# A change to a kernel

A Trainium2 kernel in raw Bass. Each change is traced through the code before it is run; then its result is given, and at the end why.

## The inputs

From the reference program:

~~~python
kernel_name = 'mk_adaln_d1_jaxref_r4_22f9aa'
~~~

The reference program's inputs, by name, type and shape:

~~~text
L0_attn_x: float32 [2, 1024, 512]
L0_attn_Wq: float32 [512, 512]
L0_attn_Wk: float32 [32, 512]
L0_attn_Wv: float32 [32, 512]
L0_attn_Wo: float32 [512, 512]
L0_attn_w_pre: float32 [512]
L0_attn_w_qn: float32 [32]
L0_attn_w_kn: float32 [32]
L0_ffn_router_weight: float32 [64, 512]
L0_ffn_e_bias: float32 [64]
L0_ffn_w_gate: float32 [64, 512, 176]
L0_ffn_w_up: float32 [64, 512, 176]
L0_ffn_w_down: float32 [64, 176, 512]
L0_ffn_sh_gate: float32 [512, 176]
L0_ffn_sh_up: float32 [512, 176]
L0_ffn_sh_down: float32 [176, 512]
L0_c: float32 [2, 512]
L0_wmod: float32 [512, 3072]
~~~

## The kernel

This version passes the check below. Parts that the changes do not touch are left out, as marked.

~~~python
import concourse.bass as bass
from concourse import mybir
from contextlib import ExitStack
B, S, D = 2, 1024, 512
H, HD = 16, 32
P = 128
NTOK = B * S
TPB = S // P
NT = NTOK // P
CH = 512
TPC = CH // P
QC = S // CH
KC = D // P
GH = 4
NG = H // GH
E, EI, TOPK, GROUPS, TOPG = 64, 176, 8, 8, 4
CAP = 2 * 1024 * TOPK // E
HALVES = CAP // P
NSLOT = E * CAP
ROUTED_SCALE = 2.5
LN_EPS, RMS_EPS = 1e-5, 1e-6
EXTRA = CAP
IA = 112
IB = EI - IA
IBP = 96
NSH = NTOK // CAP
UNITS_B = sum(NG * 2 * TPC * (qc + 1) for qc in range(QC))
PVS_B = UNITS_B // 2
C_ID = 0
C_COS = P
C_SIN = C_COS + TPB * HD
C_EROW = C_SIN + TPB * HD
C_TRI = C_EROW + E
C_TRASH = C_TRI + GROUPS * GROUPS
NCONST = C_TRASH + TPB * TOPK
def build_program(nc, x, c_t, wmod, wq_t, wkv_t, wo_t, w_pre, w_qn, w_kn, router_t, e_bias,
                  gate_up, w_down, sh_gate_up, sh_down, consts, masks, tokids, slot_init, out):
    f32, f32r, bf16, i32 = mybir.dt.float32, mybir.dt.float32r, mybir.dt.bfloat16, mybir.dt.int32
    ALU, ACT, AX = mybir.AluOpType, mybir.ActivationFunctionType, mybir.AxisListType
    ds = bass.ds
    h2_dram = nc.dram_tensor("h2_dram", [NTOK + EXTRA, D], f32).ap()
    acc_dram = nc.dram_tensor("acc_dram", [NTOK + EXTRA, D], f32).ap()
    slot_dram = nc.dram_tensor("slot_dram", [NSLOT + TPB * TOPK * P, 2], i32).ap()
    ctx = ExitStack()
    with ctx:
        def sem(name):
            return ctx.enter_context(nc.semaphore(name))
        def sb(where, name, shape, dt=f32):
            return where.enter_context(nc.sbuf_tensor(name, shape, dt))
# ... lines 50 to 54 left out
        gb = sb(ctx, "gb", [P, B, D])
# ... lines 56 to 99 left out
        RG = TPB * GROUPS
# ... lines 101 to 127 left out
        key8 = sb(rout, "key8", [P, TPB, TOPK])
# ... lines 129 to 155 left out
        att.close()
        moe = ExitStack()
        sh_gu = sb(moe, "sh_gu", [P, KC, 2 * EI])
        sh_da = sb(moe, "sh_da", [IA, D])
        sh_db = sb(moe, "sh_db", [IBP, D])
        xg = [sb(moe, f"xg{p}", [P, HALVES, D]) for p in range(2)]
        xgT = [sb(moe, f"xgT{p}", [P, KC, CAP]) for p in range(2)]
        gact_a = [sb(moe, f"gact_a{p}", [IA, CAP]) for p in range(2)]
        gact_b = [sb(moe, f"gact_b{p}", [IB, CAP]) for p in range(2)]
        hid_a = [sb(moe, f"hid_a{p}", [IA, CAP]) for p in range(2)]
        hid_b = [sb(moe, f"hid_b{p}", [IBP, CAP]) for p in range(2)]
        y = [sb(moe, f"y{p}", [P, HALVES, D]) for p in range(2)]
        e_gu = [sb(moe, f"e_gu{p}", [P, KC, 2 * EI]) for p in range(2)]
        e_da = [sb(moe, f"e_da{p}", [IA, D]) for p in range(2)]
        e_db = [sb(moe, f"e_db{p}", [IBP, D]) for p in range(2)]
        slots = sb(moe, "slots", [P, E * HALVES, 2], i32)
        from_ix = [sb(moe, f"from_ix{q}", [P, HALVES], i32) for q in range(4)]
        to_ix = [sb(moe, f"to_ix{q}", [P, HALVES], i32) for q in range(4)]
# ... lines 174 to 177 left out
        ps = ctx.enter_context(nc.psum_tensor("ps", [P, 8, 512], f32))
        def pair(n):
            return ps[:, 2 * n:2 * n + 2, :]
        o_tile = qh[:, :, :].rearrange("p (g j) d -> p g (j d)", j=GH)
# ... lines 182 to 194 left out
        s_sh_w = sem("s_sh_w")
        s_wu = [sem(f"s_wu{p}") for p in range(2)]
        s_wd = [sem(f"s_wd{p}") for p in range(2)]
# ... lines 198 to 205 left out
         s_max, s_nmax, s_st, s_qT) = (sem("s_" + n) for n in (
             "var", "rstd", "xn", "xT", "hT", "q", "qk", "rope", "ms", "rr", "parts", "pack", "packT", "mm",
             "max", "nmax", "st", "qT"))
        s_sc, s_exp, s_mask, s_pv, s_on, s_sq = (sem("s_" + n) for n in ("sc", "exp", "mask", "pv", "on", "sq"))
        (s_oss, s_oms, s_orstd, s_at, s_atd, s_var2, s_rstd2, s_h2, s_h2t, s_h2T, s_lg, s_ex, s_sel, s_pos,
         s_pay) = (sem("s_" + n) for n in (
             "oss", "oms", "orstd", "at", "atd", "var2", "rstd2", "h2", "h2t", "h2T", "lg", "ex", "sel", "pos",
             "pay"))
        s_T, s_xa, s_xd, s_gu, s_act, s_hid, s_dn, s_ya, s_yd = (sem("s_e" + n) for n in (
            "T", "xa", "xd", "gu", "act", "hid", "dn", "ya", "yd"))
        s_from, s_to, s_fin = sem("s_from"), sem("s_to"), sem("s_fin")
        s_ot = sem("s_ot")
        s_yfree = sem("s_yfree")
        s_step = sem("s_step")
        def hold(eng, semaphore, value):
            eng.wait_ge(semaphore, value)
            eng.sem_inc(s_step, 1)
        def xtile(t):
            return xres[:, ds(t, 1), :].rearrange("p a n -> p (a n)")
        def rows(b, tile):
            return tile[:, ds(b, 1), :].rearrange("p a n -> p (a n)")
        AT_PROJECT, AT_TURN, AT_LOGITS = 1, 5, 7
        STORED = (TPC + TPC // 2, TPC // 2)
        SLOTTED = 16 * TPB * TOPK
        block = ctx.enter_context(nc.Block())
        @block.sync
        def _(sp):
# ... lines 233 to 244 left out
            with sp.Fori(0, B) as b:
                with sp.Fori(0, TPC) as ii:
                    t = b * TPB + ii
                    sp.wait_ge(s_h2, t + 1)
                    sp.dma_start(h2_dram[ds(t * P, P), :], h2[:, 0, :]).then_inc(s_h2_out[0], 16)
                for ii in range(TPC):
                    t = b * TPB + (TPC + ii)
                    sp.wait_ge(s_h2, t + 1)
                    sp.dma_start(h2_dram[ds(t * P, P), :], h2[:, ii % 2, :]).then_inc(s_h2_out[ii % 2], 16)
            sp.wait_ge(s_lg, NT)
            sp.dma_start(sh_gu[:, :, :], sh_gate_up).then_inc(s_sh_w, 16)
            sp.dma_start(sh_da[:, :], sh_down[0:IA, :]).then_inc(s_sh_w, 16)
            sp.dma_start(sh_db[0:IB, :], sh_down[IA:EI, :]).then_inc(s_sh_w, 16)
            def load_up(e, p):
                sp.dma_start(e_gu[p][:, :, :], gate_up[ds(e, 1), :, :, :].rearrange("a p c n -> p (a c) n"))\
                  .then_inc(s_wu[p], 16)
            def load_down(e, p):
                sp.dma_start(e_da[p][:, :], w_down[ds(e, 1), 0:IA, :].rearrange("a i n -> (a i) n"))\
                  .then_inc(s_wd[p], 16)
                sp.dma_start(e_db[p][0:IB, :], w_down[ds(e, 1), IA:EI, :].rearrange("a i n -> (a i) n"))\
                  .then_inc(s_wd[p], 16)
            for p in range(2):
                sp.wait_ge(s_h2_out[p], 16 * B * STORED[p])
            with sp.Fori(0, NSH // 2) as i:
                for p in range(2):
                    n = i * 2 + p
                    sp.wait_ge(s_T, n + 1)
                    for h in range(HALVES):
                        sp.dma_start(xg[p][:, h, :], h2_dram[ds(n * CAP + h * P, P), :]).then_inc(s_xg[p], 16)
            for p in range(2):
                load_up(p, p)
                load_down(p, p)
            with sp.Fori(0, E // 2 - 1) as i:
                for p in range(2):
                    e = i * 2 + p
                    sp.wait_ge(s_gu, e + NSH + 3)
                    load_up(e + 2, p)
                    sp.wait_ge(s_dn, e + NSH + 3)
                    load_down(e + 2, p)
            sp.wait_ge(s_added, 16 * HALVES * E)
            av = acc_dram[0:NTOK, :].rearrange("(t p) n -> p t n", p=P)
            ov = out.rearrange("(t p) n -> p t n", p=P)
# ... lines 287 to 296 left out
        def _(pool):
            def inv_sqrt(dst, src, n):
                return pool.tensor_tensor(dst, src, mhalf[:, 0:n], ALU.pow)
            def fill_slots(ii):
                for j in range(TOPK):
                    pool.indirect_dma_start(
                        out=slot_dram, out_offset=bass.IndirectOffsetOnAxis(ap=idx8[:, ii, j:j + 1], axis=0),
                        in_=pay[:, ii, j, :], in_offset=None).then_inc(s_slot, 16)
# ... lines 305 to 308 left out
            def head_rms(b, i):
                hold(pool, s_ms, b * TPB + (i + 1))
                inv_sqrt(rr[:, :], ms[:, :], H + 1).then_inc(s_rr, 1)
            def tile_rstd(t, slot):
                hold(pool, s_var2, t + 1)
                inv_sqrt(rstd2[:, slot:slot + 1], ve2[:, slot:slot + 1], 1).then_inc(s_rstd2, 1)
# ... lines 315 to 330 left out
            def row_rms(b, qc):
                hold(pool, s_oms, b * QC + (qc + 1))
                inv_sqrt(orstd[:, qc, :], oms[:, :], TPC).then_inc(s_orstd, 1)
            with pool.Fori(0, B) as b:
# ... lines 335 to 348 left out
                for ii in range(TPC):
                    tile_rstd(b * TPB + (TPC + ii), ii % 2)
            pool.wait_ge(s_pay, B + 1)
            for i in range(TPB):
                fill_slots(i)
# ... lines 354 to 357 left out
            def gather(e, q):
                n = e + NSH
                hold(pool, s_T, n + 1)
                pool.tensor_copy(from_ix[q][:, :], slots[:, ds(e * HALVES, HALVES), 0]).then_inc(s_from, 1)
                hold(pool, s_from, e + 1)
                for h in range(HALVES):
                    pool.indirect_dma_start(
                        out=xg[q % 2][:, h, :], out_offset=None, in_=h2_dram,
                        in_offset=bass.IndirectOffsetOnAxis(ap=from_ix[q][:, h:h + 1], axis=0)).then_inc(s_eg[q % 2], 16)
            def add_rows(e, q):
                pool.tensor_copy(to_ix[q][:, :], slots[:, ds(e * HALVES, HALVES), 0]).then_inc(s_to, 1)
                hold(pool, s_to, e + 1)
                hold(pool, s_ya, e + NSH + 1)
                hold(pool, s_yd, e + NSH + 1)
                pool.wait_ge(s_added, e * (16 * HALVES))
                pool.sem_inc(s_yfree, 1)
                for h in range(HALVES):
                    pool.indirect_dma_start(
                        out=acc_dram, out_offset=bass.IndirectOffsetOnAxis(ap=to_ix[q][:, h:h + 1], axis=0),
                        in_=y[q % 2][:, h, :], in_offset=None, compute_op=ALU.add).then_inc(s_added, 16)
            gather(0, 0)
            gather(1, 1)
            gather(2, 2)
            with pool.Fori(0, E // 4 - 1) as i:
                for q in range(4):
                    gather(i * 4 + (q + 3), (q + 3) % 4)
                    add_rows(i * 4 + q, q)
            for q in range(4):
                e = E - 4 + q
                if q < 1:
                    gather(e + 3, q + 3)
                add_rows(e, q)
        @block.scalar
        def _(act):
            act.dma_start(con[:, :], consts).then_inc(s_small, 16)
# ... lines 393 to 404 left out
            def modulate(b, i):
                t = b * TPB + i
                hold(act, s_xT, t + 1)
                hold(act, s_q, b * TPB + max(i - 1, 0))
                for cc in range(KC):
                    last = act.activation(hT[:, i % 2, cc, :], ps[:, 6, cc * P:(cc + 1) * P], ACT.Identity,
                                          bias=mcol[:, 0, cc, ds(b, 1)], scale=mcol[:, 1, cc, ds(b, 1)])
                last.then_inc(s_hT, 1)
            def project(b, i):
                t = b * TPB + i
                hold(act, s_rope, t)
                hold(act, s_on, b * (QC * NG))
                act.wait_ge(s_q, t + 1)
                act.activation(qk[:, 0:H, :], ps[:, 4, :].rearrange("p (h d) -> p h d", d=HD), ACT.Copy)
                act.activation(qk[:, H, :], ps[:, 7, 0:HD], ACT.Copy)
                act.activation(v_sb[:, i, :], ps[:, 7, HD:2 * HD], ACT.Copy).then_inc(s_qk, 1)
            def pack(b, i):
                t = b * TPB + i
                act.wait_ge(s_pack, t + 1)
                act.activation(qpT[:, :, :], ps[:, 5, :].rearrange("p (g t) -> p g t", t=P), ACT.Copy)
                act.activation(kT[:, i * P:i * P + P], ps[:, 7, 0:P], ACT.Copy)
                for j in range(GH):
                    r = slice(HD * j, HD * j + HD)
                    last = act.activation(kpad[r, j, i * P:i * P + P], ps[r, 7, P:2 * P], ACT.Copy)
                last.then_inc(s_packT, 1)
            def stack(b, i):
                ii = i % TPC
                for q4 in range(NG):
                    act.wait_ge(s_st, (b * TPB + i) * NG + q4 + 1)
                    act.activation(qT[:, GH * q4:GH * q4 + GH, ii * P:ii * P + P],
                                   ps[:, 5 + 2 * (q4 % 2), :].rearrange("p (g t) -> p g t", t=P), ACT.Copy)\
                       .then_inc(s_qT, 1)
            act.wait_ge(s_modv, 1)
            act.sem_inc(s_exp, 2)
            def exponentials(b, qc):
                kts = TPC * (qc + 1)
                with act.Fori(0, NG) as g:
                    for kt in range(kts):
# ... lines 443 to 445 left out
                        for pr in range(2):
                            unit = b * UNITS_B + qc * (NG * 2 * TPC) + g * (2 * kts) + (2 * kt + pr)
                            act.wait_ge(s_sc, unit + 1)
                            act.activation(probs[:, kt % 2, 2 * pr:2 * pr + 2, off:CH],
                                           pair(pr)[:, :, off:CH], ACT.Exp).then_inc(s_exp, 1)
                        if qc == 1 and kt == AT_TURN + 1:
                            rows_T(b * TPB + g, 6, 0, b * TPB + g)
            def rows_T(t, bank, slot, routed):
                hold(act, s_lg, routed)
                act.wait_ge(s_h2t, t + 1)
                act.activation(h2T[:, slot, :, :], ps[:, bank, :].rearrange("p (c t) -> p c t", t=P), ACT.Copy)\
                   .then_inc(s_h2T, 1)
# ... lines 458 to 473 left out
                hold(act, s_lg, (b + 1) * TPB)
                act.activation(ex[:, :, :], ps[:, 7, :].rearrange("p (t e) -> p t e", e=E), ACT.Exp,
                               scale=-1.0).then_inc(s_ex, 1)
            def x_out(n, p):
                hold(act, s_gu, n + 1)
                act.wait_ge(s_T, n + 3)
                act.activation(xgT[p][:, 0:2, :], ps[:, 0, :].rearrange("p (c t) -> p c t", t=CAP), ACT.Copy)\
                   .then_inc(s_xa, 1)
            def gates(n, p):
                hold(act, s_hid, n + 1)
                act.wait_ge(s_gu, n + 3)
                act.activation(gact_a[p][:, :], ps[0:IA, 2 + p, 0:CAP], ACT.Silu)
                act.activation(gact_b[p][:, :], ps[0:IB, 4 + p, 0:CAP], ACT.Silu).then_inc(s_act, 1)
            x_out(0, 0)
            gates(0, 0)
            x_out(1, 1)
            with act.Fori(0, NSH // 2) as i:
                for p in range(2):
                    n = i * 2 + p
                    gates(n + 1, 1 - p)
                    x_out(n + 2, p)
            def weighted(e, p):
                hold(act, s_yfree, e)
                act.wait_ge(s_slots_in, 16)
                hold(act, s_dn, e + NSH + 3)
                act.activation(y[p][:, 0, :], ps[:, 6, :], ACT.Copy,
                               scale=slots[:, ds(e * HALVES, 1), 1].bitcast(f32)).then_inc(s_ya, 1)
            with act.Fori(0, E // 2 - 1) as i:
                for p in range(2):
                    gates(i * 2 + (p + NSH + 1), 1 - p)
                    x_out(i * 2 + (p + NSH + 2), p)
                    weighted(i * 2 + p, p)
            gates(E + NSH - 1, 1)
            for p in range(2):
                weighted(E - 2 + p, p)
        @block.tensor
        def _(pe):
# ... lines 511 to 532 left out
            def turn_x(b, i):
                t = b * TPB + i
                pe.wait_ge(s_hT, t)
                pe.wait_ge(s_xn, t + 1)
                for cc in range(KC):
                    last = pe.transpose(ps[:, 6, cc * P:(cc + 1) * P], xn[:, i % 2, cc * P:(cc + 1) * P], ident)
                last.then_inc(s_xT, 1)
            def project(b, i, step):
                t = b * TPB + i
                cc = step % KC
                if step == 0:
                    pe.wait_ge(s_hT, t + 1)
                if step < KC:
                    pe.matmul(ps[:, 4, :], hT[:, i % 2, cc, :], wq[:, cc, :], start=(cc == 0), stop=(cc == KC - 1))
                else:
                    last = pe.matmul(ps[:, 7, 0:2 * HD], hT[:, i % 2, cc, :], wkv[:, cc, :],
                                     start=(cc == 0), stop=(cc == KC - 1))
                    if step == 2 * KC - 1:
                        last.then_inc(s_q, 1)
            def pack(b, i):
                t = b * TPB + i
                pe.wait_ge(s_parts, t + 1)
                pe.wait_ge(s_qk, t + 1)
                pe.wait_ge(s_qT, t * NG)
                pe.transpose(ps[:, 7, 0:P], ks[:, :], ident)
                pe.transpose(ps[:, 7, P:2 * P], kh4[:, :, :].rearrange("p j d -> p (j d)"), ident)
                for g in range(NG):
                    last = pe.transpose(ps[:, 5, g * P:(g + 1) * P], qh[:, GH * g:GH * g + GH, :].rearrange("p j d -> p (j d)"), ident)
                last.then_inc(s_pack, 1)
# ... lines 562 to 579 left out
            def stack(b, i):
                t = b * TPB + i
                pe.wait_ge(s_nmax, t + 1)
                if i < TPB - 1:
                    pe.wait_ge(s_qk, t + 2)
                for q4 in range(NG):
                    if q4 >= 2:
                        pe.wait_ge(s_qT, t * NG + (q4 - 1))
                    for j in range(GH):
                        last = pe.transpose(ps[:, 5 + 2 * (q4 % 2), j * P:(j + 1) * P], qs[:, i % 2, GH * q4 + j, :], ident)
                    last.then_inc(s_st, 1)
# ... lines 591 to 593 left out
                def scores(g, kt):
                    off = max(0, kt - TPC * qc) * P
                    for pr in range(2):
                        unit = b * UNITS_B + qc * (NG * 2 * TPC) + g * (2 * kts) + (2 * kt + pr)
                        hold(pe, s_exp, unit + 1)
                        for jj in range(2):
                            last = pe.matmul(ps[:, 2 * pr + jj, off:CH], kT[:, kt * P:kt * P + P],
                                             qT[:, ds(g * GH + (2 * pr + jj), 1), off:CH], start=True, stop=True)
                        last.then_inc(s_sc, 1)
# ... lines 603 to 629 left out
            def square_sums(b, qc):
                pe.wait_ge(s_sq, b * (QC * NG) + (qc + 1) * NG)
                for ii in range(TPC):
                    last = pe.matmul(ps[:, 6 - 4 * qc, ii:ii + 1], osq[:, ii * P:ii * P + P], ones[:, 0:1],
                                     start=True, stop=True)
                last.then_inc(s_oss, 1)
            def out_project(rows_t, bank):
                for g in range(NG):
                    last = pe.matmul(ps[:, bank, :], rows_t[:, g, :], wo[:, g, :], start=(g == 0), stop=(g == NG - 1))
                last.then_inc(s_at, 1)
            def turn(t, bank, slot):
                pe.wait_ge(s_h2, t + 1)
                for cc in range(KC):
                    last = pe.transpose(ps[:, bank, cc * P:(cc + 1) * P], h2[:, slot, cc * P:(cc + 1) * P], ident)
                last.then_inc(s_h2t, 1)
            def logits(t, i, slot):
                pe.wait_ge(s_h2T, t + 1)
                for cc in range(KC):
                    last = pe.matmul(ps[:, 7, ds(i * E, E)], h2T[:, slot, cc, :], rw[:, cc, :],
                                     start=(cc == 0), stop=(cc == KC - 1))
                last.then_inc(s_lg, 1)
            def finish_chunk(b):
                def project_tile(ii):
                    if ii >= 2:
                        pe.wait_ge(s_atd, b * TPB + (TPC + ii - 1))
                    out_project(oT[:, 1, :, ii * P:ii * P + P], 4 + 2 * (ii % 2))
# ... lines 656 to 663 left out
            def count(b):
                pe.wait_ge(s_sel, b + 1)
                for i in range(TPB):
                    dst = ps[:, 7, i * E:(i + 1) * E]
                    pe.matmul(dst, ones_b[:, :], seen_b[:, :], start=True, stop=False)
                    for before in range(i):
                        pe.matmul(dst, ones_b[:, :], sel_b[:, before, :], start=False, stop=False)
                    last = pe.matmul(dst, upper_b[:, :], sel_b[:, i, :], start=False, stop=True)
                last.then_inc(s_pos, 1)
            with pe.Fori(0, B) as b:
                turn_x(b, 0)
                turn_x(b, 1)
                pe.wait_ge(s_pay, b + 1)
                for step in range(2 * KC):
                    project(b, 0, step)
# ... lines 679 to 693 left out
            pe.sem_inc(s_dn, 2)
            def turn_rows(n, p, arrived, loads):
                pe.wait_ge(s_xa, n)
                pe.wait_ge(s_xd, n)
                pe.wait_ge(arrived[p], loads * 32)
                for cc in range(KC):
                    for h in range(HALVES):
                        col = (cc % 2) * CAP + h * P
                        last = pe.transpose(ps[:, cc // 2, col:col + P], xg[p][:, h, cc * P:(cc + 1) * P], ident)
                last.then_inc(s_T, 1)
            def up(n, p, w):
                pe.wait_ge(s_xa, n + 1)
                pe.wait_ge(s_xd, n + 1)
                pe.wait_ge(s_hid, n + 1)
                for s, col in enumerate((0, IA + 2 * IB)):
                    for cc in range(KC):
                        pe.matmul(ps[0:IA, 2 + p, s * CAP:(s + 1) * CAP], w[:, cc, col:col + IA], xgT[p][:, cc, :],
                                  start=(cc == 0), stop=(cc == KC - 1))
                for cc in range(KC):
                    last = pe.matmul(ps[:, 4 + p, 0:CAP], w[:, cc, IA:IA + 2 * IB], xgT[p][:, cc, :],
                                     start=(cc == 0), stop=(cc == KC - 1))
                last.then_inc(s_gu, 1)
            def down(n, p, wa, wb):
                pe.wait_ge(s_hid, n + 3)
                pe.wait_ge(s_ya, n)
                pe.wait_ge(s_yd, n)
                for h in range(HALVES):
                    pe.matmul(ps[:, 6 + h, :], hid_a[p][:, h * P:(h + 1) * P], wa[:, :], start=True, stop=False)
                    last = pe.matmul(ps[:, 6 + h, :], hid_b[p][:, h * P:(h + 1) * P], wb[:, :], start=False, stop=True)
                last.then_inc(s_dn, 1)
            turn_rows(0, 0, s_xg, 1)
            pe.wait_ge(s_sh_w, 48)
            up(0, 0, sh_gu)
            turn_rows(1, 1, s_xg, 1)
            with pe.Fori(0, NSH // 2 - 1) as i:
                for p in range(2):
                    n = i * 2 + p
                    up(n + 1, 1 - p, sh_gu)
                    turn_rows(n + 2, p, s_xg, i + 2)
                    down(n, p, sh_da, sh_db)
            def expert_up(e, p, loads):
                pe.wait_ge(s_wu[p], loads * 16)
                up(e + NSH, p, e_gu[p])
            def expert_down(e, p, loads):
                pe.wait_ge(s_wd[p], loads * 32)
                down(e + NSH, p, e_da[p], e_db[p])
            up(NSH - 1, 1, sh_gu)
            turn_rows(NSH, 0, s_eg, 1)
            down(NSH - 2, 0, sh_da, sh_db)
            expert_up(0, 0, 1)
            turn_rows(NSH + 1, 1, s_eg, 1)
            down(NSH - 1, 1, sh_da, sh_db)
            with pe.Fori(0, E // 2 - 1) as i:
                for p in range(2):
                    e = i * 2 + p
                    expert_up(e + 1, 1 - p, i + (1 + p))
                    turn_rows(e + (NSH + 2), p, s_eg, i + 2)
                    expert_down(e, p, i + 1)
            expert_up(E - 1, 1, E // 2)
            for p in range(2):
                expert_down(E - 2 + p, p, E // 2)
        @block.vector
        def _(dve):
            dve.memset(qs[:, :, :, :], 0.0).then_inc(s_zero, 1)
# ... lines 758 to 778 left out
            dve.tensor_copy(mcol[:, 0, :, :], cols[:, 0, :, :])
            dve.tensor_scalar(mcol[:, 1, :, :], cols[:, 1, :, :], 1.0, None, ALU.add).then_inc(s_modv, 1)
            for n, dst in enumerate((ga, sbias, cscale, gb)):
                for b in range(B):
# ... lines 783 to 813 left out
            def normalise(b, i):
                dve.wait_ge(s_xT, b * TPB + max(i - 1, 0))
                t = b * TPB + i
                dve.tensor_scalar(xn[:, i % 2, :], xtile(t), mv[:, ds(t, 1), 0], rstd[:, ds(t, 1)],
                                  ALU.subtract, ALU.mult).then_inc(s_xn, 1)
# ... lines 819 to 895 left out
            def residual(b, qc, ii, bank, slot):
                t = b * TPB + (ii + qc * TPC)
                dve.wait_ge(s_orstd, b * QC + (qc + 1))
                dve.wait_ge(s_at, t + 1)
                dve.scalar_tensor_tensor(scratch[:, :], ps[:, bank, :], orstd[:, qc, ds(ii, 1)], rows(b, ga),
                                         ALU.mult, ALU.mult).then_inc(s_atd, 1)
                dve.drain()
                xt = xtile(t)
                dve.tensor_tensor(xt, xt, scratch[:, :], ALU.add)
                dve.drain()
                dve.bn_stats(st2[:, slot, :], xt)
                dve.drain()
                dve.bn_aggr(mv2[:, slot, :], st2[:, slot, :])
                dve.drain()
                dve.tensor_scalar(ve2[:, slot:slot + 1], mv2[:, slot, 1:2], LN_EPS, None, ALU.add).then_inc(s_var2, 1)
            def shift(b, qc, ii, slot):
                t = b * TPB + (ii + qc * TPC)
                row = h2[:, slot, :]
                dve.wait_ge(s_rstd2, t + 1)
                dve.wait_ge(s_h2_out[slot], (b * STORED[slot] + (ii if qc == 0 else TPC * (1 - slot) + ii // 2)) * 16)
                dve.wait_ge(s_h2t, b * TPB + (ii if qc == 0 else TPC + max(ii - 1, 0)))
                dve.tensor_scalar(row, xtile(t), mv2[:, slot, 0:1], rstd2[:, slot:slot + 1], ALU.subtract, ALU.mult)
                dve.drain()
                dve.tensor_tensor(row, row, rows(b, cscale), ALU.mult)
                dve.drain()
                dve.tensor_tensor(row, row, rows(b, sbias), ALU.add).then_inc(s_h2, 1)
            def route(b):
# ... lines 923 to 1015 left out
                dve.scalar_tensor_tensor(idx8[:, :, :], key8[:, :, :], -1.0, miss8[:, :, :], ALU.add, ALU.add)\
                   .then_inc(s_pay, 1)
            dve.wait_ge(s_rstd, 1)
            with dve.Fori(0, B) as b:
# ... lines 1020 to 1031 left out
                        residual(b, 1, ii + 1, 4 + 2 * ((ii + 1) % 2), (ii + 1) % 2)
                    shift(b, 1, ii, ii % 2)
                route(b)
            for p in range(2):
                dve.memset(hid_b[p][IB:IBP, :], 0.0)
                dve.memset(e_db[p][IB:IBP, :], 0.0)
            dve.memset(sh_db[IB:IBP, :], 0.0)
            dve.drain()
            dve.sem_inc(s_hid, 2)
            def x_out(n, p):
                dve.wait_ge(s_gu, n + 1)
                dve.wait_ge(s_T, n + 3)
                dve.tensor_copy(xgT[p][:, 2:4, :], ps[:, 1, :].rearrange("p (c t) -> p c t", t=CAP)).then_inc(s_xd, 1)
            def hidden(n, p):
                dve.wait_ge(s_dn, n + 1)
                dve.wait_ge(s_act, n + 1)
                dve.tensor_tensor(hid_a[p][:, :], gact_a[p][:, :], ps[0:IA, 2 + p, CAP:2 * CAP], ALU.mult)
                dve.tensor_tensor(hid_b[p][0:IB, :], gact_b[p][:, :], ps[IB:2 * IB, 4 + p, 0:CAP], ALU.mult)\
                   .then_inc(s_hid, 1)
            x_out(0, 0)
            hidden(0, 0)
            x_out(1, 1)
            with dve.Fori(0, NSH // 2) as i:
                for p in range(2):
                    n = i * 2 + p
                    hidden(n + 1, 1 - p)
                    x_out(n + 2, p)
                    dve.wait_ge(s_dn, n + 3)
                    for h, done in enumerate((s_ya, s_yd)):
                        dve.tensor_tensor(y[p][:, h, :], ps[:, 6 + h, :], rows(i // (NSH // 2 // B), gb), ALU.mult)\
                           .then_inc(done, 1)
                    dve.drain()
                    for h in range(HALVES):
                        xt = xtile(n * HALVES + h)
                        dve.tensor_tensor(xt, xt, y[p][:, h, :], ALU.add)
                    dve.drain()
            def weighted(e, p):
                dve.wait_ge(s_yfree, e)
                dve.wait_ge(s_dn, e + NSH + 3)
                dve.tensor_scalar(y[p][:, 1, :], ps[:, 7, :], slots[:, ds(e * HALVES + 1, 1), 1].bitcast(f32), None,
                                  ALU.mult).then_inc(s_yd, 1)
            dve.wait_ge(s_slots_in, 16)
            with dve.Fori(0, E // 2 - 1) as i:
                for p in range(2):
                    hidden(i * 2 + (p + NSH + 1), 1 - p)
                    x_out(i * 2 + (p + NSH + 2), p)
                    weighted(i * 2 + p, p)
            hidden(E + NSH - 1, 1)
            for p in range(2):
                weighted(E - 2 + p, p)
            for c in range(NT // TPC):
                dve.wait_ge(s_fin_in[c % 2], 16 * (c // 2 + 1))
# ... lines 1084 to 1086 left out
                xc = xres[:, TPC * c:TPC * c + TPC, :]
                dve.tensor_tensor(xc, xc, part, ALU.add).then_inc(s_fin, 1)
def shape_constants(np):
    p = np.arange(P)
# ... lines 1091 to 1109 left out
def kernel(**inputs):
# ... lines 1111 to 1140 left out
    args = [nc.dram_tensor(f"in_{n}", v.shape, mybir.dt.from_np(v.dtype), kind="ExternalInput").ap()
            for n, v in arrays.items()]
    out = nc.dram_tensor("out", (NTOK, D), mybir.dt.float32, kind="ExternalOutput").ap()
# ... lines 1144 to 1147 left out
~~~

## The check

Each version is built for the chip and then run in the instruction-level simulator with its race detector on. The run must end, and the outputs must be finite and agree with the reference within bounds. A version can fail by a data race, a semaphore race, a deadlock, NaN or inf, wrong values, a read of memory that it has not written, or a refusal by the build. The simulator fills memory that was never written with NaN and refuses most reads of bytes that still belong to an earlier tile.

## Change 1, to the kernel above

~~~diff
--- before.py
+++ after.py
@@ -22,7 +22,6 @@
 EXTRA = CAP
 IA = 112
 IB = EI - IA
-IBP = 96
 NSH = NTOK // CAP
 UNITS_B = sum(NG * 2 * TPC * (qc + 1) for qc in range(QC))
 PVS_B = UNITS_B // 2
@@ -156,18 +155,26 @@
         att.close()
         moe = ExitStack()
         sh_gu = sb(moe, "sh_gu", [P, KC, 2 * EI])
-        sh_da = sb(moe, "sh_da", [IA, D])
-        sh_db = sb(moe, "sh_db", [IBP, D])
+        sh_d = sb(moe, "sh_d", [IA, 2, D])
         xg = [sb(moe, f"xg{p}", [P, HALVES, D]) for p in range(2)]
-        xgT = [sb(moe, f"xgT{p}", [P, KC, CAP]) for p in range(2)]
+        x_hi = [sb(moe, f"x_hi{p}", [P, KC, CAP], f32r) for p in range(2)]
+        x_lo = [sb(moe, f"x_lo{p}", [P, KC, CAP], f32r) for p in range(2)]
+        sh_gu_hi = sb(moe, "sh_gu_hi", [P, KC, 2 * EI], f32r)
+        sh_gu_lo = sb(moe, "sh_gu_lo", [P, KC, 2 * EI], f32r)
+        sh_d_hi = sb(moe, "sh_d_hi", [IA, 2, D], f32r)
+        sh_d_lo = sb(moe, "sh_d_lo", [IA, 2, D], f32r)
         gact_a = [sb(moe, f"gact_a{p}", [IA, CAP]) for p in range(2)]
         gact_b = [sb(moe, f"gact_b{p}", [IB, CAP]) for p in range(2)]
-        hid_a = [sb(moe, f"hid_a{p}", [IA, CAP]) for p in range(2)]
-        hid_b = [sb(moe, f"hid_b{p}", [IBP, CAP]) for p in range(2)]
+        hid = sb(moe, "hid", [IA, 2, CAP])
+        hid_hi = [sb(moe, f"hid_hi{p}", [IA, 2, CAP], f32r) for p in range(2)]
+        hid_lo = [sb(moe, f"hid_lo{p}", [IA, 2, CAP], f32r) for p in range(2)]
         y = [sb(moe, f"y{p}", [P, HALVES, D]) for p in range(2)]
         e_gu = [sb(moe, f"e_gu{p}", [P, KC, 2 * EI]) for p in range(2)]
-        e_da = [sb(moe, f"e_da{p}", [IA, D]) for p in range(2)]
-        e_db = [sb(moe, f"e_db{p}", [IBP, D]) for p in range(2)]
+        e_d = [sb(moe, f"e_d{p}", [IA, 2, D]) for p in range(2)]
+        e_gu_hi = [sb(moe, f"e_gu_hi{p}", [P, KC, 2 * EI], f32r) for p in range(2)]
+        e_gu_lo = [sb(moe, f"e_gu_lo{p}", [P, KC, 2 * EI], f32r) for p in range(2)]
+        e_d_hi = [sb(moe, f"e_d_hi{p}", [IA, 2, D], f32r) for p in range(2)]
+        e_d_lo = [sb(moe, f"e_d_lo{p}", [IA, 2, D], f32r) for p in range(2)]
         slots = sb(moe, "slots", [P, E * HALVES, 2], i32)
         from_ix = [sb(moe, f"from_ix{q}", [P, HALVES], i32) for q in range(4)]
         to_ix = [sb(moe, f"to_ix{q}", [P, HALVES], i32) for q in range(4)]
@@ -211,8 +218,10 @@
          s_pay) = (sem("s_" + n) for n in (
              "oss", "oms", "orstd", "at", "atd", "var2", "rstd2", "h2", "h2t", "h2T", "lg", "ex", "sel", "pos",
              "pay"))
-        s_T, s_xa, s_xd, s_gu, s_act, s_hid, s_dn, s_ya, s_yd = (sem("s_e" + n) for n in (
-            "T", "xa", "xd", "gu", "act", "hid", "dn", "ya", "yd"))
+        s_T, s_xa, s_xd, s_gu, s_act, s_hidden, s_hh, s_hid, s_dn, s_ya, s_yd = (sem("s_e" + n) for n in (
+            "T", "xa", "xd", "gu", "act", "hidden", "hh", "hid", "dn", "ya", "yd"))
+        s_guh, s_gul, s_dh, s_dl, s_dp, s_shh, s_shl, s_pads = (sem("s_" + n) for n in (
+            "guh", "gul", "dh", "dl", "dp", "shh", "shl", "pads"))
         s_from, s_to, s_fin = sem("s_from"), sem("s_to"), sem("s_fin")
         s_ot = sem("s_ot")
         s_yfree = sem("s_yfree")
@@ -253,15 +262,15 @@
                     sp.dma_start(h2_dram[ds(t * P, P), :], h2[:, ii % 2, :]).then_inc(s_h2_out[ii % 2], 16)
             sp.wait_ge(s_lg, NT)
             sp.dma_start(sh_gu[:, :, :], sh_gate_up).then_inc(s_sh_w, 16)
-            sp.dma_start(sh_da[:, :], sh_down[0:IA, :]).then_inc(s_sh_w, 16)
-            sp.dma_start(sh_db[0:IB, :], sh_down[IA:EI, :]).then_inc(s_sh_w, 16)
+            sp.dma_start(sh_d[:, 0, :], sh_down[0:IA, :]).then_inc(s_sh_w, 16)
+            sp.dma_start(sh_d[0:IB, 1, :], sh_down[IA:EI, :]).then_inc(s_sh_w, 16)
             def load_up(e, p):
                 sp.dma_start(e_gu[p][:, :, :], gate_up[ds(e, 1), :, :, :].rearrange("a p c n -> p (a c) n"))\
                   .then_inc(s_wu[p], 16)
             def load_down(e, p):
-                sp.dma_start(e_da[p][:, :], w_down[ds(e, 1), 0:IA, :].rearrange("a i n -> (a i) n"))\
+                sp.dma_start(e_d[p][:, 0, :], w_down[ds(e, 1), 0:IA, :].rearrange("a i n -> (a i) n"))\
                   .then_inc(s_wd[p], 16)
-                sp.dma_start(e_db[p][0:IB, :], w_down[ds(e, 1), IA:EI, :].rearrange("a i n -> (a i) n"))\
+                sp.dma_start(e_d[p][0:IB, 1, :], w_down[ds(e, 1), IA:EI, :].rearrange("a i n -> (a i) n"))\
                   .then_inc(s_wd[p], 16)
             for p in range(2):
                 sp.wait_ge(s_h2_out[p], 16 * B * STORED[p])
@@ -271,15 +280,17 @@
                     sp.wait_ge(s_T, n + 1)
                     for h in range(HALVES):
                         sp.dma_start(xg[p][:, h, :], h2_dram[ds(n * CAP + h * P, P), :]).then_inc(s_xg[p], 16)
+            sp.wait_ge(s_pay, B + 1)
             for p in range(2):
                 load_up(p, p)
                 load_down(p, p)
             with sp.Fori(0, E // 2 - 1) as i:
                 for p in range(2):
                     e = i * 2 + p
-                    sp.wait_ge(s_gu, e + NSH + 3)
+                    sp.wait_ge(s_gul, e + 1)
                     load_up(e + 2, p)
-                    sp.wait_ge(s_dn, e + NSH + 3)
+                    sp.wait_ge(s_dl, e + 1)
+                    sp.wait_ge(s_dp, e + 1)
                     load_down(e + 2, p)
             sp.wait_ge(s_added, 16 * HALVES * E)
             av = acc_dram[0:NTOK, :].rearrange("(t p) n -> p t n", p=P)
@@ -364,6 +375,10 @@
                     pool.indirect_dma_start(
                         out=xg[q % 2][:, h, :], out_offset=None, in_=h2_dram,
                         in_offset=bass.IndirectOffsetOnAxis(ap=from_ix[q][:, h:h + 1], axis=0)).then_inc(s_eg[q % 2], 16)
+            def down_lo(e, p):
+                hold(pool, s_dh, e + 1)
+                pool.tensor_tensor(e_d_lo[p][:, 1, :], e_d[p][:, 1, :], e_d_hi[p][:, 1, :].bitcast(f32), ALU.subtract)\
+                    .then_inc(s_dp, 1)
             def add_rows(e, q):
                 pool.tensor_copy(to_ix[q][:, :], slots[:, ds(e * HALVES, HALVES), 0]).then_inc(s_to, 1)
                 hold(pool, s_to, e + 1)
@@ -378,14 +393,18 @@
             gather(0, 0)
             gather(1, 1)
             gather(2, 2)
+            down_lo(0, 0)
             with pool.Fori(0, E // 4 - 1) as i:
                 for q in range(4):
                     gather(i * 4 + (q + 3), (q + 3) % 4)
+                    down_lo(i * 4 + (q + 1), (q + 1) % 2)
                     add_rows(i * 4 + q, q)
             for q in range(4):
                 e = E - 4 + q
                 if q < 1:
                     gather(e + 3, q + 3)
+                if q < 3:
+                    down_lo(e + 1, (q + 1) % 2)
                 add_rows(e, q)
         @block.scalar
         def _(act):
@@ -474,24 +493,51 @@
                 hold(act, s_lg, (b + 1) * TPB)
                 act.activation(ex[:, :, :], ps[:, 7, :].rearrange("p (t e) -> p t e", e=E), ACT.Exp,
                                scale=-1.0).then_inc(s_ex, 1)
-            def x_out(n, p):
+            flat = "p a n -> p (a n)"
+            def rows_hi(n, p):
                 hold(act, s_gu, n + 1)
                 act.wait_ge(s_T, n + 3)
-                act.activation(xgT[p][:, 0:2, :], ps[:, 0, :].rearrange("p (c t) -> p c t", t=CAP), ACT.Copy)\
-                   .then_inc(s_xa, 1)
+                act.activation(x_hi[p][:, :, :].rearrange(flat), pair(0).rearrange(flat), ACT.Copy).then_inc(s_xa, 1)
             def gates(n, p):
-                hold(act, s_hid, n + 1)
+                hold(act, s_hidden, n + 1)
                 act.wait_ge(s_gu, n + 3)
                 act.activation(gact_a[p][:, :], ps[0:IA, 2 + p, 0:CAP], ACT.Silu)
                 act.activation(gact_b[p][:, :], ps[0:IB, 4 + p, 0:CAP], ACT.Silu).then_inc(s_act, 1)
-            x_out(0, 0)
+            def hidden_hi(n, p):
+                hold(act, s_dn, n + 1)
+                act.wait_ge(s_hidden, n + 3)
+                act.activation(hid_hi[p][:, :, :].rearrange(flat), hid[:, :, :].rearrange(flat), ACT.Copy)\
+                   .then_inc(s_hh, 1)
+            def up_hi(e, p, loads):
+                hold(act, s_gu, e + (NSH + 1))
+                hold(act, s_wu[p], loads * 16)
+                act.activation(e_gu_hi[p][:, :, :].rearrange(flat), e_gu[p][:, :, :].rearrange(flat), ACT.Copy)\
+                   .then_inc(s_guh, 1)
+            def down_hi(e, p, loads):
+                hold(act, s_dn, e + (NSH + 1))
+                hold(act, s_wd[p], loads * 32)
+                act.activation(e_d_hi[p][:, :, :].rearrange(flat), e_d[p][:, :, :].rearrange(flat), ACT.Copy)\
+                   .then_inc(s_dh, 1)
+            act.wait_ge(s_sh_w, 48)
+            act.activation(sh_gu_hi[:, :, :].rearrange(flat), sh_gu[:, :, :].rearrange(flat), ACT.Copy)
+            rows_hi(0, 0)
+            act.wait_ge(s_pads, 1)
+            act.activation(sh_d_hi[:, :, :].rearrange(flat), sh_d[:, :, :].rearrange(flat), ACT.Copy).then_inc(s_shh, 1)
             gates(0, 0)
-            x_out(1, 1)
-            with act.Fori(0, NSH // 2) as i:
+            rows_hi(1, 1)
+            hidden_hi(0, 0)
+            def step(n, p):
+                gates(n + 1, 1 - p)
+                rows_hi(n + 2, p)
+                hidden_hi(n + 1, 1 - p)
+            with act.Fori(0, NSH // 2 - 1) as i:
                 for p in range(2):
-                    n = i * 2 + p
-                    gates(n + 1, 1 - p)
-                    x_out(n + 2, p)
+                    step(i * 2 + p, p)
+            up_hi(0, 0, 1)
+            step(NSH - 2, 0)
+            up_hi(1, 1, 1)
+            down_hi(0, 0, 1)
+            step(NSH - 1, 1)
             def weighted(e, p):
                 hold(act, s_yfree, e)
                 act.wait_ge(s_slots_in, 16)
@@ -500,10 +546,14 @@
                                scale=slots[:, ds(e * HALVES, 1), 1].bitcast(f32)).then_inc(s_ya, 1)
             with act.Fori(0, E // 2 - 1) as i:
                 for p in range(2):
-                    gates(i * 2 + (p + NSH + 1), 1 - p)
-                    x_out(i * 2 + (p + NSH + 2), p)
-                    weighted(i * 2 + p, p)
+                    e = i * 2 + p
+                    up_hi(e + 2, p, i + 2)
+                    down_hi(e + 1, 1 - p, i + (1 + p))
+                    step(e + NSH, p)
+                    weighted(e, p)
+            down_hi(E - 1, 1, E // 2)
             gates(E + NSH - 1, 1)
+            hidden_hi(E + NSH - 1, 1)
             for p in range(2):
                 weighted(E - 2 + p, p)
         @block.tensor
@@ -701,57 +751,60 @@
                         col = (cc % 2) * CAP + h * P
                         last = pe.transpose(ps[:, cc // 2, col:col + P], xg[p][:, h, cc * P:(cc + 1) * P], ident)
                 last.then_inc(s_T, 1)
-            def up(n, p, w):
+            def up(n, p, w_hi, w_lo):
+                pe.wait_ge(s_hidden, n + 1)
                 pe.wait_ge(s_xa, n + 1)
-                pe.wait_ge(s_xd, n + 1)
+                for k, (w, rows_t) in enumerate(((w_hi, x_hi[p]), (w_lo, x_hi[p]), (w_hi, x_lo[p]))):
+                    if k == 2:
+                        pe.wait_ge(s_xd, n + 1)
+                    for dst, col, wide in ((ps[0:IA, 2 + p, 0:CAP], 0, IA), (ps[0:IA, 2 + p, CAP:2 * CAP], IA + 2 * IB, IA),
+                                           (ps[:, 4 + p, 0:CAP], IA, 2 * IB)):
+                        for cc in range(KC):
+                            last = pe.matmul(dst, w[:, cc, col:col + wide], rows_t[:, cc, :],
+                                             start=(k == 0 and cc == 0), stop=(k == 2 and cc == KC - 1))
+                last.then_inc(s_gu, 1)
+            def down(n, p, w_hi, w_lo):
                 pe.wait_ge(s_hid, n + 1)
-                for s, col in enumerate((0, IA + 2 * IB)):
-                    for cc in range(KC):
-                        pe.matmul(ps[0:IA, 2 + p, s * CAP:(s + 1) * CAP], w[:, cc, col:col + IA], xgT[p][:, cc, :],
-                                  start=(cc == 0), stop=(cc == KC - 1))
-                for cc in range(KC):
-                    last = pe.matmul(ps[:, 4 + p, 0:CAP], w[:, cc, IA:IA + 2 * IB], xgT[p][:, cc, :],
-                                     start=(cc == 0), stop=(cc == KC - 1))
-                last.then_inc(s_gu, 1)
-            def down(n, p, wa, wb):
-                pe.wait_ge(s_hid, n + 3)
                 pe.wait_ge(s_ya, n)
                 pe.wait_ge(s_yd, n)
                 for h in range(HALVES):
-                    pe.matmul(ps[:, 6 + h, :], hid_a[p][:, h * P:(h + 1) * P], wa[:, :], start=True, stop=False)
-                    last = pe.matmul(ps[:, 6 + h, :], hid_b[p][:, h * P:(h + 1) * P], wb[:, :], start=False, stop=True)
+                    for k, (left, w) in enumerate(((hid_hi[p], w_hi), (hid_hi[p], w_lo), (hid_lo[p], w_hi))):
+                        for u in range(2):
+                            last = pe.matmul(ps[:, 6 + h, :], left[:, u, h * P:(h + 1) * P], w[:, u, :],
+                                             start=(k == 0 and u == 0), stop=(k == 2 and u == 1))
                 last.then_inc(s_dn, 1)
             turn_rows(0, 0, s_xg, 1)
-            pe.wait_ge(s_sh_w, 48)
-            up(0, 0, sh_gu)
+            pe.wait_ge(s_shl, 1)
+            up(0, 0, sh_gu_hi, sh_gu_lo)
             turn_rows(1, 1, s_xg, 1)
             with pe.Fori(0, NSH // 2 - 1) as i:
                 for p in range(2):
                     n = i * 2 + p
-                    up(n + 1, 1 - p, sh_gu)
+                    up(n + 1, 1 - p, sh_gu_hi, sh_gu_lo)
                     turn_rows(n + 2, p, s_xg, i + 2)
-                    down(n, p, sh_da, sh_db)
-            def expert_up(e, p, loads):
-                pe.wait_ge(s_wu[p], loads * 16)
-                up(e + NSH, p, e_gu[p])
-            def expert_down(e, p, loads):
-                pe.wait_ge(s_wd[p], loads * 32)
-                down(e + NSH, p, e_da[p], e_db[p])
-            up(NSH - 1, 1, sh_gu)
+                    down(n, p, sh_d_hi, sh_d_lo)
+            def expert_up(e, p):
+                pe.wait_ge(s_gul, e + 1)
+                up(e + NSH, p, e_gu_hi[p], e_gu_lo[p])
+            def expert_down(e, p):
+                pe.wait_ge(s_dl, e + 1)
+                pe.wait_ge(s_dp, e + 1)
+                down(e + NSH, p, e_d_hi[p], e_d_lo[p])
+            up(NSH - 1, 1, sh_gu_hi, sh_gu_lo)
             turn_rows(NSH, 0, s_eg, 1)
-            down(NSH - 2, 0, sh_da, sh_db)
-            expert_up(0, 0, 1)
+            down(NSH - 2, 0, sh_d_hi, sh_d_lo)
+            expert_up(0, 0)
             turn_rows(NSH + 1, 1, s_eg, 1)
-            down(NSH - 1, 1, sh_da, sh_db)
+            down(NSH - 1, 1, sh_d_hi, sh_d_lo)
             with pe.Fori(0, E // 2 - 1) as i:
                 for p in range(2):
                     e = i * 2 + p
-                    expert_up(e + 1, 1 - p, i + (1 + p))
+                    expert_up(e + 1, 1 - p)
                     turn_rows(e + (NSH + 2), p, s_eg, i + 2)
-                    expert_down(e, p, i + 1)
-            expert_up(E - 1, 1, E // 2)
+                    expert_down(e, p)
+            expert_up(E - 1, 1)
             for p in range(2):
-                expert_down(E - 2 + p, p, E // 2)
+                expert_down(E - 2 + p, p)
         @block.vector
         def _(dve):
             dve.memset(qs[:, :, :, :], 0.0).then_inc(s_zero, 1)
@@ -1032,39 +1085,67 @@
                         residual(b, 1, ii + 1, 4 + 2 * ((ii + 1) % 2), (ii + 1) % 2)
                     shift(b, 1, ii, ii % 2)
                 route(b)
-            for p in range(2):
-                dve.memset(hid_b[p][IB:IBP, :], 0.0)
-                dve.memset(e_db[p][IB:IBP, :], 0.0)
-            dve.memset(sh_db[IB:IBP, :], 0.0)
+            for tile in (sh_d, e_d[0], e_d[1]):
+                dve.memset(tile[IB:IA, 1, :], 0.0)
+            dve.memset(hid[:, 1, :], 0.0).then_inc(s_pads, 1)
             dve.drain()
-            dve.sem_inc(s_hid, 2)
-            def x_out(n, p):
-                dve.wait_ge(s_gu, n + 1)
-                dve.wait_ge(s_T, n + 3)
-                dve.tensor_copy(xgT[p][:, 2:4, :], ps[:, 1, :].rearrange("p (c t) -> p c t", t=CAP)).then_inc(s_xd, 1)
+            dve.sem_inc(s_hidden, 2)
+            flat = "p a n -> p (a n)"
+            def lo_part(dst, whole, hi):
+                return dve.tensor_tensor(dst[:, :, :].rearrange(flat), whole[:, :, :].rearrange(flat),
+                                         hi[:, :, :].bitcast(f32).rearrange(flat), ALU.subtract)
+            def rows_lo(n, p):
+                dve.wait_ge(s_xa, n + 1)
+                lo_part(x_lo[p], pair(0), x_hi[p]).then_inc(s_xd, 1)
             def hidden(n, p):
-                dve.wait_ge(s_dn, n + 1)
+                dve.wait_ge(s_hh, n)
                 dve.wait_ge(s_act, n + 1)
-                dve.tensor_tensor(hid_a[p][:, :], gact_a[p][:, :], ps[0:IA, 2 + p, CAP:2 * CAP], ALU.mult)
-                dve.tensor_tensor(hid_b[p][0:IB, :], gact_b[p][:, :], ps[IB:2 * IB, 4 + p, 0:CAP], ALU.mult)\
-                   .then_inc(s_hid, 1)
-            x_out(0, 0)
+                dve.tensor_tensor(hid[:, 0, :], gact_a[p][:, :], ps[0:IA, 2 + p, CAP:2 * CAP], ALU.mult)
+                dve.tensor_tensor(hid[0:IB, 1, :], gact_b[p][:, :], ps[IB:2 * IB, 4 + p, 0:CAP], ALU.mult)\
+                   .then_inc(s_hidden, 1)
+            def hidden_lo(n, p):
+                dve.wait_ge(s_hh, n + 1)
+                lo_part(hid_lo[p], hid, hid_hi[p]).then_inc(s_hid, 1)
+                dve.drain()
+            def up_lo(e, p):
+                dve.wait_ge(s_guh, e + 1)
+                lo_part(e_gu_lo[p], e_gu[p], e_gu_hi[p]).then_inc(s_gul, 1)
+            def down_lo(e, p):
+                dve.wait_ge(s_dh, e + 1)
+                dve.tensor_tensor(e_d_lo[p][:, 0, :], e_d[p][:, 0, :], e_d_hi[p][:, 0, :].bitcast(f32), ALU.subtract)\
+                   .then_inc(s_dl, 1)
+            def step(n, p):
+                hidden(n + 1, 1 - p)
+                rows_lo(n + 2, p)
+                hidden_lo(n + 1, 1 - p)
+            def shared_out(n, p, b):
+                dve.wait_ge(s_dn, n + 3)
+                for h, done in enumerate((s_ya, s_yd)):
+                    dve.tensor_tensor(y[p][:, h, :], ps[:, 6 + h, :], b, ALU.mult).then_inc(done, 1)
+                dve.drain()
+                for h in range(HALVES):
+                    xt = xtile(n * HALVES + h)
+                    dve.tensor_tensor(xt, xt, y[p][:, h, :], ALU.add)
+                dve.drain()
+            dve.wait_ge(s_shh, 1)
+            lo_part(sh_gu_lo, sh_gu, sh_gu_hi)
+            lo_part(sh_d_lo, sh_d, sh_d_hi).then_inc(s_shl, 1)
+            rows_lo(0, 0)
             hidden(0, 0)
-            x_out(1, 1)
-            with dve.Fori(0, NSH // 2) as i:
+            rows_lo(1, 1)
+            hidden_lo(0, 0)
+            with dve.Fori(0, NSH // 2 - 1) as i:
                 for p in range(2):
                     n = i * 2 + p
-                    hidden(n + 1, 1 - p)
-                    x_out(n + 2, p)
-                    dve.wait_ge(s_dn, n + 3)
-                    for h, done in enumerate((s_ya, s_yd)):
-                        dve.tensor_tensor(y[p][:, h, :], ps[:, 6 + h, :], rows(i // (NSH // 2 // B), gb), ALU.mult)\
-                           .then_inc(done, 1)
-                    dve.drain()
-                    for h in range(HALVES):
-                        xt = xtile(n * HALVES + h)
-                        dve.tensor_tensor(xt, xt, y[p][:, h, :], ALU.add)
-                    dve.drain()
+                    step(n, p)
+                    shared_out(n, p, rows(i // (NSH // 2 // B), gb))
+            up_lo(0, 0)
+            step(NSH - 2, 0)
+            shared_out(NSH - 2, 0, gb[:, B - 1, :])
+            up_lo(1, 1)
+            down_lo(0, 0)
+            step(NSH - 1, 1)
+            shared_out(NSH - 1, 1, gb[:, B - 1, :])
             def weighted(e, p):
                 dve.wait_ge(s_yfree, e)
                 dve.wait_ge(s_dn, e + NSH + 3)
@@ -1073,10 +1154,14 @@
             dve.wait_ge(s_slots_in, 16)
             with dve.Fori(0, E // 2 - 1) as i:
                 for p in range(2):
-                    hidden(i * 2 + (p + NSH + 1), 1 - p)
-                    x_out(i * 2 + (p + NSH + 2), p)
-                    weighted(i * 2 + p, p)
+                    e = i * 2 + p
+                    up_lo(e + 2, p)
+                    down_lo(e + 1, 1 - p)
+                    step(e + NSH, p)
+                    weighted(e, p)
+            down_lo(E - 1, 1)
             hidden(E + NSH - 1, 1)
+            hidden_lo(E + NSH - 1, 1)
             for p in range(2):
                 weighted(E - 2 + p, p)
             for c in range(NT // TPC):
~~~

### Trace

1. The diff, in order.
   - Constants and SBUF: `IBP` goes. `sh_da`/`sh_db` become `sh_d` [IA, 2, D], and the expert down weights become `e_d`. `xgT` becomes `x_hi`/`x_lo`, and `hid_a`/`hid_b` become one `hid` plus paired `hid_hi`/`hid_lo`. hi/lo f32r copies are added for all weights.
   - Semaphores: `s_hidden`, `s_hh`, `s_guh`, `s_gul`, `s_dh`, `s_dl`, `s_dp`, `s_shh`, `s_shl` and `s_pads` are added.
   - SP: new destinations, a wait on `s_pay`, and reload waits on `s_gul`, `s_dl`, `s_dp`.
   - Pool: `down_lo` subtracts the u=1 half of `e_d`.
   - ACT: writes the hi parts of rows, hidden and weights.
   - PE: `up` and `down` do three products each; `up` uses banks 2+p and 4+p, `down` uses banks 6 and 7.
   - DVE: writes the lo parts, and the shared loop is peeled.

2. Constants: CAP = 2·1024·8/64 = 256, HALVES = 2, NSH = 2048/256 = 8, KC = 4, IA = 112, IB = 64. `moe` bytes per partition: sh_gu 5632, sh_d 4096, xg 8192, x_hi+x_lo 16384, shared hi/lo 11264+8192, gact 4096, hid 2048, hid_hi+lo 8192, y 8192, e_gu 11264, e_d 8192, expert hi/lo 22528+16384, slots 1024, and small indices. That is about 136 KB, against about 63 KB before. The other live tiles (`xres` 32 KB, `gb` 4 KB and unprinted ones) cannot be totalled, so space stays unproven but is not visibly over about 208 KB.

3. Padding. Are `sh_d[64:112, 1]` and the `e_d` pads written before they are read? `dve.memset(tile[IB:IA, 1, :], 0.0)` writes them, `s_pads` follows on the `hid` memset, and ACT has `act.wait_ge(s_pads, 1)` before `sh_d_hi`. `down_hi` comes later on the same queue. `hid[64:112, 1]` is zeroed once, and `hidden` writes only rows 0:64 of it. The pads close.

4. Does `hid`, a single buffer, get overwritten early? `hidden(n)` waits `s_hh >= n`, which is `hidden_hi(n-1)` done. `hidden_lo(n-1)` is earlier on DVE and ends in `dve.drain()`. `hidden_hi(n)` waits `s_hidden >= n + 3`; the seed is 2, so that is `hidden(n)` done. It also waits `s_dn >= n + 1`, which is `down(n-2)` done, freeing `hid_hi[p]`. `hidden_lo` inherits that through `s_hh`. At n = 0 the waits are 0, 3 and 1, and all are met. `down(n)` waits `s_hid >= n + 1`, given by `hidden_lo(n)`, whose counter has no seed now. Consistent.

5. Rows. `rows_hi(n)` waits `s_gu >= n + 1` (`up(n-2)` done). `rows_lo` waits `s_xa >= n + 1`, so ACT and DVE read banks 0 and 1 in turn. `turn_rows(n)` waits `s_xa` and `s_xd` at n before it rewrites those banks. `up` waits `s_xd` only at k == 2, the first use of `x_lo`. The waits dropped from the old DVE `x_out` are carried by ACT. No race appears here.

6. Can the weight chain hang? `up_hi(0, 0, 1)` needs `s_gu >= 9`, which is `up(6)`, issued in the shared loop's last trip (n = 5). It also needs the SP load, after `s_T >= 8`. `down_hi(0, 0, 1)` needs `s_dn >= 9`, which is `down(6)`, after `turn_rows(8)`, after `rows_hi(7)` in step(5). Pool's `down_lo(1, 1)` needs `s_dh >= 2`, from ACT's first expert trip, which needs `s_dn >= 10` (`down(7)`). Before it, `gather(3)` needs `s_T >= 12` (`turn_rows(9)`), which rests on nothing later in Pool. A middle trip shifts every number equally. At the end, `down_lo(E-1)` on Pool is issued at q = 2 and `down_hi(E-1, 1, 32)` matches the 32 loads of slot 1. SP reloads `e_gu[p]` after `s_gul >= e + 1` and `e_d[p]` after both `s_dl` and `s_dp`, so all readers are done. No cycle.

7. Operands. `lo_part(x_lo[p], pair(0), x_hi[p])` has one PSUM input on DVE. Pool's `down_lo` touches SBUF only. The `hidden` PSUM reads are unchanged. Each matmul output is 256 or 512 fp32 columns in one bank. The Trainium skill does not say how f32r rounds on a ScalarE write.

8. PSUM accumulation in `up`. The loop nest is `for k, (w, rows_t)` outside and `for dst, col, wide in` inside, with `start=(k == 0 and cc == 0)`. The first two destinations are `ps[0:IA, 2 + p, 0:CAP]` and `ps[0:IA, 2 + p, CAP:2 * CAP]`: the same bank 2+p, columns 0–255 and 256–511, both on partitions 0–111, so all four quadrants. Are two groups open at once in that bank?

9. Trace of bank 2 at n = 0. At k = 0, group A (gate, columns 0–255) runs cc = 0 with start, then cc = 1..3 adding. Its bits are set and it holds `w_hi`·`x_hi`. Group B (up, columns 256–511) then runs cc = 0 with `start=True`. The Trainium skill's PSUM page states that such a matmul clears the written bits over the whole 2 KiB bank on the quadrants it writes, not just its own columns, and leaves the data. A's bits are now clear. At k = 1, A's cc = 0 has start False, finds the bits clear, and overwrites the `w_hi`·`x_hi` sum with one slice of `w_lo`·`x_hi`. The rest add. Group B has its bits set and keeps its sum.

10. Did the removed code have this? There `for s, col` held the whole cc loop, so A finished (stop at cc = KC-1) before B's start; nothing added to A afterwards. The reordering to put k outermost is what exposes it. Bank 4+p holds one group, so its start is safe. `down` runs one group per bank: k and u inner, h outer. It is sound.

11. Consequence: gate columns 0–111 end as `w_lo`·`x_hi` + `w_hi`·`x_lo`, the small correction terms only. `gact_a` = Silu of nearly 0, about 0, so units 0–111 of 176 vanish from every shared and routed expert. All numbers remain finite. This happens on every n, both p, and on every schedule, because PE issues matmuls in order.

12. Remaining place: `sp.wait_ge(s_pay, B + 1)` before the first expert load covers DVE's last `route`. Whether ACT's early write of `sh_gu_hi` or `x_hi` could reuse bytes still read by `route` depends on unprinted allocations; left open.

13. Weighing: the build and space are plausible, the waits traced close, and the possible overlay race rests on unseen lines. The lost gate sum is certain from printed lines and, by the PSUM page, raises no error on the chip, so the likely outcome is finite, wrong outputs.

Verdict before the run: it gives wrong values (chance of passing: 6 in 100).

### Result

The version failed with a data race.

~~~text
RaceCondition: Single-core race (core 0)
WRITE(e_d1) without proper synchronization with prior op READ(key8) which is DVE instruction #1030, but this WRITE is only synchronized with DVE instructions through #1029.
Prior Instruction I-5918 : DVE TensorScalarPtr out=[dt.int32@idx8_set:[[64, 128], [1, 64]]] in=[dt.float32@key8_set:[[64, 128], [1, 64]], -1, dt.float32@miss8_set:[[64, 128], [1, 64]]] op0=AluOpType.add reverse0=False op1=AluOpType.add reverse1=False apply_transpose=False is_tensor_scalar_addr=False is_scalar_tensor_tensor=True is_tensor_tensor_scan=False negate_second_output=False  update:S[s_pay]++1
Current Instruction I-5923 : DVE Memset out=[dt.float32@e_d1_set+66048:[[1024, 48], [1, 512]]] mode=Const constant=0 
~~~

## Trying a fix

The message names two DVE instructions. I-5918, #1030, is `route`'s last `scalar_tensor_tensor`, which reads `key8` and increments `s_pay`; I-5923 is the memset of rows 64 to 111 of `e_d1`. `key8` belongs to `rout`, so `e_d1` evidently reuses its bytes. The change moved the tiles and set `dve.memset(tile[IB:IA, 1, :], 0.0)` directly behind `route(b)`; the `dve.drain()` below comes after the memsets. SP's new wait on `s_pay` does not order DVE's own writes. A repair must finish the reads before any memset; one drain ahead of the loop covers all four, `hid` included. The lost gate sum of steps 8 to 11 is a separate printed fault: each group in bank 2+p must end before the next one's start.

~~~diff
--- before.py
+++ after.py
@@ -755,9 +755,8 @@
                 pe.wait_ge(s_hidden, n + 1)
                 pe.wait_ge(s_xa, n + 1)
-                for k, (w, rows_t) in enumerate(((w_hi, x_hi[p]), (w_lo, x_hi[p]), (w_hi, x_lo[p]))):
-                    if k == 2:
-                        pe.wait_ge(s_xd, n + 1)
-                    for dst, col, wide in ((ps[0:IA, 2 + p, 0:CAP], 0, IA), (ps[0:IA, 2 + p, CAP:2 * CAP], IA + 2 * IB, IA),
-                                           (ps[:, 4 + p, 0:CAP], IA, 2 * IB)):
+                pe.wait_ge(s_xd, n + 1)
+                for dst, col, wide in ((ps[0:IA, 2 + p, 0:CAP], 0, IA), (ps[0:IA, 2 + p, CAP:2 * CAP], IA + 2 * IB, IA),
+                                       (ps[:, 4 + p, 0:CAP], IA, 2 * IB)):
+                    for k, (w, rows_t) in enumerate(((w_hi, x_hi[p]), (w_lo, x_hi[p]), (w_hi, x_lo[p]))):
                         for cc in range(KC):
                             last = pe.matmul(dst, w[:, cc, col:col + wide], rows_t[:, cc, :],
@@ -1086,4 +1085,5 @@
                     shift(b, 1, ii, ii % 2)
                 route(b)
+            dve.drain()
             for tile in (sh_d, e_d[0], e_d[1]):
                 dve.memset(tile[IB:IA, 1, :], 0.0)
~~~

The drain completes every `route` access before DVE writes the reused bytes. In `up`, each destination now receives its twelve matmuls before another start touches the bank. Moving the `s_xd` wait earlier adds no cycle, since `rows_lo(n)` needs `s_xa` and earlier work, never part of `up(n)`. SBUF and the semaphore counts stay unchanged. The remaining risk is another overlay with unprinted `rout` tiles, such as one still read by Pool's slot DMAs, or the f32r accuracy; both seem less likely than a pass. Chance of passing: 79 in 100.

The patched version passed the check.

The run confirms that the two hunks together pass; neither was run alone, so neither is proven by itself, and the patched version was not run on a chip. The drain cures the reported race. The regrouped second `start` still clears the bank's bits, but harmlessly, because the first group has nothing left to add. Hoisting `pe.wait_ge(s_xd, n + 1)` adds more order than needed, giving up the change's overlap of `x_hi` products with `rows_lo`. "must end" is too strong for the chip: by the PSUM page, `start` on the gate group alone also serves there. "before any memset" is also stricter than the message, which names only the memset of `e_d[1]`; the two memsets ahead of it were not reported.

## Why change 1 failed

The rule comes from the message: program order on the Vector engine does not count as synchronization for this checker, so a write over expired bytes needs the earlier read to be finished, by a drain or a wait. The old kernel also memset pads straight after `route(b)`, of `hid_b`, `e_db` and `sh_db`; its smaller tiles likely missed `key8`.

By the Trainium skill's model of held Vector instructions, a chip would probably not meet this race: an instruction whose output starts in another 32-partition quadrant than the previous SBUF output starts only when every earlier one has finished, and the first memset starts at partition 64, while `idx8` covers all 128 partitions from 0. On that model the drain only satisfies the checker, whereas the regrouping mends a fault that a chip would meet.

The trace in hindsight. Step 3 closed the pads by asking only whether they were written before their readers. It never asked whose bytes the memsets overwrite. Step 12 raised the reuse of old bytes, but only for SP loads and ACT writes, and left it open. Step 13 then put the overlay race down to unseen lines, although both instructions of the race are printed and only the addresses are not. The verdict of wrong values therefore named the wrong failure.

The printed code shows the tail of `route`, the memsets right after it, `dve.drain()` only behind them, and `moe` tiles that roughly doubled in total and so moved. An undrained neighbour on the same engine was the thing to test.

The bank 2+p fault of steps 8 to 11 stands by the bank-wide clearing rule, but the race stopped the run first, so no run showed it.

To carry over. When SBUF tiles are resized or moved over a closed or expiring scope, check the first write to each new tile against the last reads and writes of the old scope, those on the same engine included, and look for a drain or wait between them.
